# A change to a kernel

A Trainium2 kernel in raw Bass. Each change is traced through the code before it is run; then its result is given, and at the end why.

## The inputs

From the reference program:

~~~python
kernel_name = 'mk_lm_tower_d1_tok_ids512_r4_daef56'
~~~

The reference program's inputs, by name, type and shape:

~~~text
x: int32 [16, 256]
fside_BS_position: float32 [16, 256]
L0_tok_embeddings: float32 [3072, 128]
L0_tok_centers: float32 [3072]
L0_tok_log_variances: float32 [3072]
L0_attn_W_DQ: float32 [128, 64]
L0_attn_W_UQ: float32 [64, 256]
L0_attn_W_QR: float32 [64, 256]
L0_attn_W_DKV: float32 [128, 128]
L0_attn_W_UK: float32 [128, 64]
L0_attn_W_UV: float32 [128, 128]
L0_attn_W_KR: float32 [128, 64]
L0_attn_W_VR: float32 [128, 512]
L0_attn_W_O: float32 [512, 128]
L0_attn_q_ln_w: float32 [64]
L0_attn_kv_ln_w: float32 [128]
L0_attn_q_head_norm_w: float32 [64]
L0_attn_k_head_norm_w: float32 [64]
L0_ffn_w1: float32 [64, 128, 256]
L0_ffn_b1: float32 [64, 256]
L0_ffn_w2: float32 [64, 256, 128]
L0_ffn_b2: float32 [64, 128]
L0_ffn_router_w: float32 [128, 64]
L0_ffn_router_b: float32 [64]
~~~

## The kernel

This version passes the check below. Parts that the changes do not touch are left out, as marked.

~~~python
from contextlib import ExitStack
from dataclasses import dataclass
import numpy as np
import concourse.bass as bass
from concourse import mybir
F32 = mybir.dt.float32
F32R = mybir.dt.float32r
I32 = mybir.dt.int32
ACT = mybir.ActivationFunctionType
ALU = mybir.AluOpType
AX = mybir.AxisListType
P = 128
BATCH, SEQ, DIM = 16, 256, 128
TOKENS = BATCH * SEQ
TILES = TOKENS // P
# ... lines 16 to 27 left out
MASKED = -1.0e30
# ... lines 29 to 39 left out
BLOCKS = 24
HALVES = 2
SLOTS = 128
HALF_SLOTS = BLOCKS * SLOTS
HALF_TILES = TILES // HALVES
SLOT_TILES = HALVES * HALF_SLOTS // P
SPILL = HALVES * HALF_SLOTS
ROWS = SPILL + TOKENS
QUAD = 4
HRING = 3
LOADS_OF_HALF = HALF_SLOTS // P // QUAD
STORES_OF_HALF = LOADS_OF_HALF // HRING
# ... lines 52 to 54 left out
NH = HEADS + KV
LOW_AT, MIDDLE_AT, HIGH_AT = 34816, 53760, 135680
LATE_AT, TABLE_AT = 201984, 214272
def after(eng, sem, value):
    if not isinstance(value, int) or value > 0:
        eng.wait_ge(sem, value)
def hold(eng, sem, value):
    eng.wait_ge(sem, value)
    if not isinstance(value, int):
        eng.nop(nofuse=True)
def chain(eng, sem, done):
    count = [done]
    def mark(instruction):
        instruction.then_inc(sem, 1)
        count[0] = count[0] + 1
    def settle():
        hold(eng, sem, count[0])
    def link(instruction):
        mark(instruction)
        settle()
    return mark, settle, link
def chained(eng, sem, done):
    return chain(eng, sem, done)[2]
def repeat(eng, step, n, body=2):
# ... lines 79 to 85 left out
def lm_tower(nc, tok, pos, emb, centers, logvar, w_dq, w_uq, w_qr, w_dkv, w_uk, w_uv, w_kr, w_vr, w_o,
             q_ln, kv_ln, q_hn, k_hn, w1, b1, w2, b2, router_rev, router_b_rev, rope_cos, rope_sin, out):
    comb_rows = nc.dram_tensor("comb_rows", [EXPERTS, TOKENS], F32, kind="Internal").ap()
    by_slot = nc.dram_tensor("by_slot", [ROWS, P], F32, kind="Internal").ap()
    early_rows = nc.dram_tensor("early_rows", [HALF_SLOTS, DIM], F32, kind="Internal").ap()
    late_rows = nc.dram_tensor("late_rows", [HALF_SLOTS + TOKENS // HALVES, DIM], F32, kind="Internal").ap()
    mixed_rows = (early_rows, late_rows)
    with ExitStack() as whole:
        scattered = [whole.enter_context(nc.semaphore(f"scattered{k}")) for k in range(HALVES)]
        rows_back = [whole.enter_context(nc.semaphore(f"rows_back{q}")) for q in range(TILES // QUAD)]
        def keep(name, shape, dt=F32):
            return whole.enter_context(nc.sbuf_tensor(name, shape, dt))
        h = keep("h", [P, TILES, DIM])
        ident = keep("ident", [P, P])
# ... lines 100 to 102 left out
        ones = keep("ones", [P, P])
        with ExitStack() as attention:
            def part(name, shape, dt=F32):
                return attention.enter_context(nc.sbuf_tensor(name, shape, dt))
# ... lines 107 to 122 left out
            wsum = part("wsum", [P, TILES])
            rsum = part("rsum", [P, TILES])
            source = part("source", [P, TILES], I32)
            mixed = part("mixed", [P, HRING, QUAD, DIM])
            stored = [attention.enter_context(nc.semaphore(f"mixed_stored{k}")) for k in range(HRING)]
            w_loaded = attention.enter_context(nc.semaphore("w_loaded"))
            late_s = Place(nc, LATE_AT)("late_s", [P, SLOT_TILES // HALVES, P])
            late_in = [attention.enter_context(nc.semaphore(f"late_in{k}")) for k in range(LOADS_OF_HALF)]
            with ExitStack() as tower:
                flag = tower.enter_context(nc.sbuf_tensor("flag", [1, 1], I32))
                e = embed_buffers(nc, tower)
                npos = tower.enter_context(nc.sbuf_tensor("npos", [P, TILES], F32))
                def load_weights(sp):
                    return load_attention(sp, w, w_loaded, w_dq, w_uq, w_qr, w_dkv, w_uk, w_uv, w_kr, w_vr, w_o,
# ... lines 137 to 146 stand in the diff
                rms = mid.enter_context(nc.sbuf_tensor("rms", [P, TILES, NH], F32))
                qkn = mid.enter_context(nc.sbuf_tensor("qkn", [P, 2, NH, HD], F32))
                v_s = mid.enter_context(nc.sbuf_tensor("v_s", [P, 2, 2, KV * HD], F32))
                q_t = mid.enter_context(nc.sbuf_tensor("q_t", [P, 2, GROUP, P], F32))
                k_t = mid.enter_context(nc.sbuf_tensor("k_t", [P, 2, SEQ], F32))
                neg_max = mid.enter_context(nc.sbuf_tensor("neg_max", [P, 4, HEADS], F32))
                rowsum = mid.enter_context(nc.sbuf_tensor("rowsum", [P, 4, HEADS], F32))
                rinv = mid.enter_context(nc.sbuf_tensor("rinv", [P, 4, HEADS], F32))
                rms_ready = mid.enter_context(nc.semaphore("rms_ready"))
                res_added = mid.enter_context(nc.semaphore("res_added"))
                tile_copied = mid.enter_context(nc.semaphore("tile_copied"))
                low = Place(nc, LOW_AT)
                middle = Place(nc, MIDDLE_AT)
                high = Place(nc, HIGH_AT)
# ... lines 161 to 165 left out
                gelu_out = high("gelu_out", [P, 4, HIDDEN // P, GT])
                weighed = high("weighed", [P, 2, GT])
                y_sum = high("y_sum", [P, SWEEPS, GROUPS, GT])
                loader = ExpertLoads(f, comb_t, comb_rows, w1, b1, w2, b2)
# ... lines 170 to 177 stand in the diff
                route(block, router, qk_normed, y_ready, mv_copied, comb_t, comb_rows, f, loader)
                experts(nc, block, mid, middle, high, h, ident, x_hi, x_lo, f, loader, b_t, gelu_out, weighed, y_sum,
                        router, out)
def load_attention(sp, w, loaded, w_dq, w_uq, w_qr, w_dkv, w_uk, w_uv, w_kr, w_vr, w_o, q_ln, kv_ln, q_hn, k_hn,
                   rope_cos, rope_sin):
    def load(to, source):
        sp.dma_start(to, source).then_inc(loaded, 16)
# ... lines 185 to 212 left out
def embed_buffers(nc, ctx):
    def sb(name, shape):
        return ctx.enter_context(nc.sbuf_tensor(name, shape, F32))
# ... lines 216 to 220 left out
def slot_rows(half, i):
    first = half * HALF_SLOTS + i * QUAD * P
    return slice(first, first + QUAD * P)
def load_slots(sp, by_slot, half, gauss_s, slots_in):
    for i in range(LOADS_OF_HALF):
        sp.dma_start(gauss_s[:, i * QUAD:(i + 1) * QUAD, :],
                     by_slot[slot_rows(half, i), :].rearrange("(p s) d -> p s d", p=P)).then_inc(slots_in[i], 16)
def store_mixed(sp, mixed, rows, i, stored):
# ... lines 229 to 235 stand in the diff
        def sb(name, shape, dt=F32):
            return ctx.enter_context(nc.sbuf_tensor("b_" + name, shape, dt))
        def sem(name):
            handle = ctx.enter_context(nc.semaphore("b_" + name))
            numbers.append(handle.num)
            return handle
# ... lines 242 to 251 left out
        edge_diag = sb("edge_diag", [BLOCKS, 3, BLOCKS])
        zeros = sb("zeros", [P, P])
        earlier = sb("earlier", [P, P])
# ... lines 255 to 258 left out
        tokpos = sb("tokpos", [P, 3, TILES])
        own = sb("own", [P, BLOCKS, TILES])
# ... lines 261 to 273 left out
        top_a = sb("top_a", [P, QUAD, 8])
        top_b = sb("top_b", [P, TILES, 8])
# ... lines 276 to 281 stand in the diff
        gauss_s = sb("gauss_s", [P, SLOT_TILES // HALVES, P])
        gauss_t = sb("gauss_t", [P, 2, QUAD * P])
        ps_g = ctx.enter_context(nc.psum_tensor("b_ps_g", [P, 4, 512], F32))
        ps_a = ctx.enter_context(nc.psum_tensor("b_ps_a", [P, 512], F32))
        ps_b = ctx.enter_context(nc.psum_tensor("b_ps_b", [P, 512], F32))
        ps_turned = ctx.enter_context(nc.psum_tensor("b_ps_turned", [P, 512], F32))
# ... lines 288 to 301 left out
        edges_spread = sem("edges_spread")
# ... lines 303 to 306 left out
        counted = sem("counted")
# ... lines 308 to 315 left out
        slots_in = [sem(f"slots_in{k}") for k in range(LOADS_OF_HALF)]
        turned = sem("turned")
        copied = sem("copied")
# ... lines 319 to 324 stand in the diff
        def load_flag(eng, name):
            eng.wait_ge(flag_ready, 1)
            flag_of[name] = eng.value_load(flag[0:1, 0:1], min_val=0, max_val=P)
        block = ctx.enter_context(nc.Block(name="by_block"))
        bases_at = slice(0, BLOCKS * HALVES)
        edges_at = slice(bases_at.stop, bases_at.stop + 3 * BLOCKS)
        def of_tile(q, k):
            return ps_g[:, 2 * (q % 2) + k // 2, (k % 2) * 2 * P:(k % 2 + 1) * 2 * P]
        @block.sync
        def _(sp):
            sp.dma_start(tok_rows[:], tok.rearrange("b (t p) -> (b t) p", p=P)).then_inc(rows_in, 16)
            sp.dma_start(pos_rows[:], pos.rearrange("b (t p) -> (b t) p", p=P)).then_inc(rows_in, 16)
            sp.dma_start(tok_all[:], tok.rearrange("(a b) s -> a (b s)", a=1).broadcast_to([BLOCKS, TOKENS])
# ... lines 338 to 341 left out
            sp.dma_start(by_slot[0:SPILL, :].rearrange("(s p) d -> p s d", p=P),
                         zeros[:].unsqueeze(1).broadcast_to([P, SLOT_TILES, P])).then_inc(cleared, 16)
            sp.dma_start(table[:], emb.rearrange("(c p) d -> p c d", p=P)).then_inc(table_in, 16)
            load_weights(sp)
            for to, row in ((e["cent"], centers), (e["neg_prec"], logvar)):
                sp.dma_start(to[:], row.rearrange("(a n) -> a n", a=1).broadcast_to([P, CENTERS])
                             ).then_inc(wide_in, 16)
            sp.dma_start(mixed_rows[1][HALF_SLOTS:, :].rearrange("(t p) d -> p t d", p=P),
                         zeros[:].unsqueeze(1).broadcast_to([P, HALF_TILES, P])).then_inc(spare_cleared, 16)
            sp.wait_ge(scattered[0], 16 * HALF_TILES)
            load_slots(sp, by_slot, 0, gauss_s, slots_in)
# ... lines 353 to 360 stand in the diff
        def _(pool):
            pool.memset(ident[:], 0.0).then_inc(consts, 1)
            pool.memset(ones[:], 1.0).then_inc(consts, 1)
            pool.memset(zeros[:], 0.0).then_inc(consts, 1)
            pool.iota(block_col[:], pattern=[[0, 1]], base=0, channel_multiplier=1,
# ... lines 366 to 371 left out
            pool.affine_select(out=ident[:], in_=ident[:], compare_op=ALU.not_equal, fill=1.0, base=0,
                               pattern=[[-1, P]], channel_multiplier=1).then_inc(masks, 1)
            pool.affine_select(out=earlier[:], in_=ones[:], compare_op=ALU.is_gt, fill=0.0, base=0,
                               pattern=[[1, P]], channel_multiplier=-1).then_inc(masks, 1)
            pool.affine_select(out=goes_on[:].rearrange("p b (a t) -> p (b a) t", a=HALVES),
                               in_=ones[:, 0:1].unsqueeze(2).broadcast_to([P, BLOCKS * HALVES, HALF_TILES]),
                               compare_op=ALU.is_gt, fill=0.0, base=0,
                               pattern=[[0, BLOCKS * HALVES], [1, HALF_TILES]],
                               channel_multiplier=0).then_inc(masks, 1)
# ... lines 381 to 386 stand in the diff
                pool.wait_ge(chosen, t + 1)
                pool.indirect_dma_start(by_slot, bass.IndirectOffsetOnAxis(ap=dest[:, t:t + 1], axis=0),
                                        gauss[:, t, :], None).then_inc(scattered[t // HALF_TILES], 16)
            pool.drain()
            load_flag(pool, "pool")
        @block.scalar
        def _(act):
            act.wait_ge(blocks_in, 32)
            act.activation(block_exp[:], blocks[:, 1, :], ACT.Exp, scale=-1.0).then_inc(block_expd, 1)
            def squares(q):
                act.wait_ge(gathered, q + 1)
                if q >= 2:
                    act.wait_ge(z_ready, q - 1)
                for k in range(QUAD):
                    t = q * QUAD + k
                    last = act.activation(square[:, q % 2, k, :], of_tile(q, k)[:, 0:P], ACT.Square,
                                          bias=npos[:, t:t + 1])
                last.then_inc(squared, 1)
            def exponentials(q):
                act.wait_ge(z_ready, q + 1)
                act.activation(gauss[:, q * QUAD:(q + 1) * QUAD, :], z[:, q % 2], ACT.Exp).then_inc(gauss_ready, 1)
            def copy_turned(i):
                act.wait_ge(turned, i + 1)
                if i >= 2:
                    act.wait_ge(mixed_ready, i - 1)
                act.activation(gauss_t[:, i % 2], ps_turned[:], ACT.Copy).then_inc(copied, 1)
            def copy_mixed(i):
                act.wait_ge(mixed_ready, i + 1)
                if i >= HRING:
                    act.wait_ge(stored[i % HRING], 16 * (i // HRING))
                act.activation(mixed[:, i % HRING].rearrange("p s d -> p (s d)"), ps_mixed[:], ACT.Copy
# ... lines 418 to 430 stand in the diff
            load_flag(act, "act")
        @block.vector
        def _(dve):
            mark, settle, link = chain(dve, step_done, 0)
            def over_blocks(of_tiles):
                return of_tiles.unsqueeze(1).broadcast_to([P, BLOCKS, TILES])
            def over_tiles(of_blocks):
                return of_blocks.unsqueeze(2).broadcast_to([P, BLOCKS, TILES])
# ... lines 439 to 445 left out
            dve.scalar_tensor_tensor(out=abs_rows[:], in0=tok_f[:], scalar=CHR_JUMP, in1=pos_rows[:],
                                     op0=ALU.mult, op1=ALU.add).then_inc(abs_ready, 1)
# ... lines 448 to 450 left out
            dve.scalar_tensor_tensor(out=first_rows[:], in0=tok_f[:], scalar=float(SLOTS), in1=low_f[:],
                                     op0=ALU.mult, op1=ALU.add).then_inc(first_ready, 1)
# ... lines 453 to 457 left out
            dve.tensor_scalar(npos[:], ps_a[:, TILES:2 * TILES], -1.0, None, ALU.mult).then_inc(npos_ready, 1)
# ... lines 459 to 473 left out
            dve.tensor_reduce(counts[:], own[:].rearrange("p b (a t) -> p (b a) t", a=HALVES), AX.X, ALU.add
                              ).then_inc(counted, 1)
# ... lines 476 to 497 left out
            link(dve.tensor_tensor(slot[:], slot[:], spill[:], ALU.add))
            dve.tensor_copy(dest[:], slot[:])
            for k in range(HALVES):
                half = slice(k * HALF_TILES, (k + 1) * HALF_TILES)
                last = dve.tensor_scalar(source[:, half], slot[:, half], float(-k * HALF_SLOTS), float(HALF_SLOTS - 1),
# ... lines 503 to 508 stand in the diff
                    dve.wait_ge(gauss_ready, q - 1)
                for k in (0, 2):
# ... lines 511 to 524 left out
                for k in tiles:
                    t = q * QUAD + k
                    dve.scalar_tensor_tensor(out=gauss[:, t, :], in0=z[:, b, k, :],
# ... lines 528 to 543 stand in the diff
                                          op1=ALU.max))
            dve.tensor_reduce(doubts[:], doubt[:], AX.X, ALU.max).then_inc(doubts_ready, 1)
            dve.wait_ge(chosen, TILES)
            link(dve.reciprocal(rsum[:], wsum[:]))
# ... lines 548 to 551 left out
        def _(pe):
# ... lines 553 to 557 left out
            pe.transpose(ps_a[:, 2 * TILES:3 * TILES], first_rows[:], ident[0:TILES, 0:TILES]).then_inc(pos_turned, 1)
# ... lines 559 to 564 left out
                    last = pe.matmul(of_tile(q, k), is_block[:, t * P:(t + 1) * P],
                                     blocks[:].rearrange("b a j -> b (a j)"), start=True, stop=True)
                last.then_inc(gathered, 1)
            pe.wait_ge(blocks_ready, 1)
            gather(0)
            pe.wait_ge(edges_ready, 1)
            pe.matmul(ps_b[:, edges_at], ones[0:BLOCKS, :], edge_diag[:].rearrange("b a c -> b (a c)"), start=True,
                      stop=True).then_inc(edges_spread, 1)
            pe.wait_ge(counted, 1)
            pe.matmul(ps_b[:, bases_at], earlier[:], counts[:], start=True, stop=True).then_inc(based, 1)
            for q in range(1, QUADS):
                gather(q)
            def turn(i):
# ... lines 578 to 582 left out
            def mix(i):
                pe.wait_ge(copied, i + 1)
                after(pe, mixed_copied, i)
                for s in range(QUAD):
                    last = pe.matmul(ps_mixed[:, s * DIM:(s + 1) * DIM], gauss_t[:, i % 2, s * P:(s + 1) * P],
                                     table[:, i * QUAD + s, :], start=True, stop=True)
                last.then_inc(mixed_ready, 1)
            pe.wait_ge(table_in, 16)
            turn(0)
            for i in range(LOADS_OF_HALF):
                if i + 1 < LOADS_OF_HALF:
                    turn(i + 1)
                else:
                    pe.wait_ge(doubts_ready, 1)
                    pe.matmul(ps_a[0:1, 3 * TILES:3 * TILES + 1], doubts[:], ones[:, 0:1], start=True, stop=True
                              ).then_inc(flag_summed, 1)
                mix(i)
# ... lines 600 to 606 stand in the diff
    with ExitStack() as ctx:
        def sb(name, shape, dt=F32):
            return ctx.enter_context(nc.sbuf_tensor("g_" + name, shape, dt))
        def sem(name):
            return signals.enter_context(nc.semaphore("g_" + name))
# ... lines 612 to 616 left out
        wsum = sb("wsum", [P, RING])
        rsum = sb("rsum", [P, RING])
# ... lines 619 to 632 left out
        rows_out = sem("rows_out")
        def engine_program(eng, name, body):
            with eng.If(flag_of[name] > 0):
# ... lines 636 to 642 stand in the diff
                if in_range(t, TILES):
                    after(act, chosen, t - (RING - 1))
                    act.activation(z[:, r, :], cent[:], ACT.Square, bias=npos[:, bass.ds(t, 1)]).then_inc(squared, 1)
# ... lines 646 to 649 left out
            def copy_out(t, k):
                if in_range(t, TILES):
                    act.wait_ge(turned, t * PARTS + (k + 1))
                    after(act, product, (t - 1) * PARTS + (k + 1))
                    act.activation(gauss_t[:, k], ps_t[k][:], ACT.Copy).then_inc(copied, 1)
# ... lines 655 to 659 left out
            def body(act):
                act.activation(neg_prec[:], neg_prec[:], ACT.Exp, scale=-1.0).then_inc(prec_exp, 1)
                repeat(act, step, TILES, RING)
# ... lines 663 to 671 stand in the diff
            def step(t, r):
# ... lines 673 to 684 stand in the diff
            def select(t, r):
                link = chained(dve, sel_step, t * 5)
                hold(dve, gauss_ready, t + 1)
# ... lines 688 to 696 left out
            def step(t, r):
# ... lines 698 to 700 left out
                if in_range(done, TILES):
                    link = chained(dve, fin_step, done)
                    link(dve.reciprocal(rsum[:, ro:ro + 1], wsum[:, ro:ro + 1]))
                    dve.wait_ge(product, (done + 1) * PARTS)
                    dve.tensor_scalar(h[:, done, :], ps_h[:, ro % 2, 0:DIM], rsum[:, ro:ro + 1], None, ALU.mult
                                      ).then_inc(tile_done, 1)
# ... lines 707 to 712 stand in the diff
                dve.tensor_scalar(neg_prec[:], neg_prec[:], -0.5, None, ALU.mult).then_inc(prec, 1)
                repeat(dve, step, TILES, RING)
# ... lines 715 to 717 left out
        @block.tensor
        def _(pe):
# ... lines 720 to 739 left out
                    multiply(t - 1, (r - 1) % 2, k)
            def body(pe):
# ... lines 742 to 754 stand in the diff
    RES_COLS = C_COLS - C_KR
    KR_AT, RES_AT = slice(0, KV * DR), slice(KV * DR, RES_COLS)
    KV_COLS = KV * (DN + HD)
    SS_KV, SS_Q = 2 * P, 2 * P + QUAD
    with ExitStack() as ctx:
        def sb(name, shape, dt=F32):
            return ctx.enter_context(nc.sbuf_tensor("p_" + name, shape, dt))
        def sem(name):
            return signals.enter_context(nc.semaphore("p_" + name))
# ... lines 764 to 822 left out
        def both(n):
            first = tile_of(n)
# ... lines 825 to 827 left out
        def square(act, n):
            if in_range(n, TILES):
                act.wait_ge(roped, n + 2)
                after(act, head_sums, n - 2)
                act.activation(sq[:, n % 4:n % 4 + 2], qk[:, both(n)], ACT.Square).then_inc(squared, 2)
# ... lines 833 to 841 left out
        def head_means(dve, q):
            if in_range(q, QUADS):
                b = q % 2
                dve.wait_ge(head_sums, (q + 1) * QUAD)
                dve.scalar_tensor_tensor(out=hs[:, b, :, 0:HEADS], in0=hs[:, b, :, 0:HEADS], scalar=1.0 / HD,
                                         in1=eps_q[:, b].unsqueeze(2).broadcast_to([P, QUAD, HEADS]),
                                         op0=ALU.mult, op1=ALU.add)
                dve.tensor_scalar(hs[:, b, :, HEADS:NH], hs[:, b, :, HEADS:NH], 1.0 / HD, RMS_EPS, ALU.mult,
                                  ALU.add).then_inc(hs_ready, 1)
        def head_rms(dve, q):
            if in_range(q, QUADS):
                dve.wait_ge(h_rooted, q + 1)
# ... lines 854 to 873 stand in the diff
                if in_range(q, QUADS):
                    act.wait_ge(var_ready, q + 1)
                    act.activation(x_root[:, q % 2], var_eps[:, q % 2], ACT.Sqrt).then_inc(x_rooted, 1)
            def norm_x(q):
                if in_range(q, QUADS):
                    act.wait_ge(ln_ready, q + 1)
                    after(act, x_turned, q)
                    for k in range(QUAD):
                        last = act.activation(xn[:, k, :], h[:, q * QUAD + k, :], ACT.Identity,
                                              scale=rstd[:, q % 2, k:k + 1], bias=shift[:, q % 2, k:k + 1])
                    last.then_inc(x_normed, 1)
            def copy_x(q):
                if in_range(q, QUADS):
                    act.wait_ge(x_turned, q + 1)
                    act.activation(x_t[:, q % 2], ps_xkv[:], ACT.Copy).then_inc(x_copied, 1)
            def copy_c(q):
                if in_range(q, QUADS):
                    act.wait_ge(c_ready, q + 1)
                    after(act, ss_ready, q)
                    act.activation(ckv_sq[:], ps_xkv[:], ACT.Square)
                    act.activation(cq_sq[:], ps_cqs[:, 0:2 * P], ACT.Square)
                    act.activation(cq_t[:, q % 2], ps_cqs[:, 0:2 * P], ACT.Copy)
                    act.activation(ckv_t[:, q % 2], ps_xkv[:], ACT.Copy).then_inc(c_copied, 1)
            def root_kv(q):
                if in_range(q, QUADS):
                    act.wait_ge(kv_mean_ready, q + 1)
                    act.activation(kv_root[:], kv_mean[:], ACT.Sqrt).then_inc(kv_rooted, 1)
            def copy_tile(n):
                if in_range(n, TILES):
# ... lines 903 to 909 left out
                    act.wait_ge(res_added, n + 1)
                    act.activation(qk[:, t, HEADS:NH, 0:DN], k_nope, ACT.Copy, scale=rms_of)
                    act.activation(qk[:, t, HEADS:NH, DN:HD], k_rope, ACT.Copy)
                    act.activation(v_all[:, t, :], ps_rkv[:, b, RES_COLS:RES_COLS + KV_COLS][:, V_AT], ACT.Copy,
                                   scale=rms_of).then_inc(tile_copied, 1)
            def copy_late_turned(i):
                act.wait_ge(late_turned, i + 1)
                if i >= 2:
                    act.wait_ge(late_mixed, i - 1)
                act.activation(late_t[:, i % 2], ps_q[:, 1 + i % 2, :], ACT.Copy).then_inc(late_t_copied, 1)
            def copy_late_mixed(i):
                act.wait_ge(late_mixed, i + 1)
                act.wait_ge(stored[i % HRING], 16 * (STORES_OF_HALF + i // HRING))
                act.activation(mixed[:, i % HRING].rearrange("p s d -> p (s d)"), ps_rkv[:, 1 + i % 2, :], ACT.Copy
                               ).then_inc(late_copied, 1)
# ... lines 925 to 941 stand in the diff
                copy_c(s)
                root_heads(act, s - 2)
                copy_tile(first + 2)
                copy_tile(first + 3)
                root_x(s + 2)
                copy_x(s + 1)
# ... lines 948 to 952 left out
        def _(dve):
            mark, settle, link = chain(dve, dve_step, 0)
            def statistics(q):
                if in_range(q, QUADS):
                    b, at = q % 2, slice(q * QUAD, (q + 1) * QUAD)
                    dve.wait_ge(rows_back[q], 16 * QUAD)
# ... lines 959 to 985 left out
            def residual(n):
                if in_range(n, TILES):
                    t = tile_of(n)
                    dve.wait_ge(products, n + 1)
                    dve.scalar_tensor_tensor(out=h[:, t, :], in0=h[:, t, :], scalar=rsum[:, t:t + 1],
                                             in1=ps_rkv[:, n % SLOTS_OF, RES_AT], op0=ALU.mult, op1=ALU.add
                                             ).then_inc(res_added, 1)
            def rotate(n):
                if in_range(n, TILES):
# ... lines 995 to 999 left out
                    dve.wait_ge(tile_copied, n + 2)
# ... lines 1001 to 1005 left out
                    dve.tensor_tensor(pair[:, :, :, DN:HD], turned_cos[:], turned_sin[:], ALU.add).then_inc(roped, 2)
# ... lines 1007 to 1011 left out
            dve.wait_ge(w_loaded, 16 * LOADS_OF_ATTENTION)
# ... lines 1013 to 1028 left out
            for s in range(1, QUADS + 1):
                first = (s - 1) * QUAD
# ... lines 1031 to 1046 left out
        def _(pe):
            pe.wait_ge(w_loaded, 16 * LOADS_OF_ATTENTION)
# ... lines 1049 to 1052 left out
            def turn_late(i):
                pe.wait_ge(late_in[i], 16)
                after(pe, late_t_copied, i - 1)
                for s in range(QUAD):
                    last = pe.transpose(ps_q[:, 1 + i % 2, s * P:(s + 1) * P], late_s[:, i * QUAD + s, :], ident[:])
                last.then_inc(late_turned, 1)
            def mix_late(i):
                pe.wait_ge(late_t_copied, i + 1)
                after(pe, late_copied, i - 1)
                for s in range(QUAD):
# ... lines 1063 to 1068 stand in the diff
                                 stop=(j == GROUP - 1))
            last.then_inc(m_ready, 1)
            def turn_x(q):
                if in_range(q, QUADS):
                    pe.wait_ge(x_normed, q + 1)
                    after(pe, c_copied, q)
                    for k in range(QUAD):
                        last = pe.transpose(ps_xkv[:, k * P:(k + 1) * P], xn[:, k, :], ident[:])
                    last.then_inc(x_turned, 1)
            def latents(q):
                if in_range(q, QUADS):
                    pe.wait_ge(x_copied, q + 1)
                    after(pe, kv_mean_ready, q)
                    for g in range(2):
                        pe.matmul(ps_cqs[g * LQ:(g + 1) * LQ, 0:2 * P], w["latent"][:, C_Q:C_KV],
                                  x_t[:, q % 2, g * 2 * P:(g + 1) * 2 * P], start=True, stop=True)
                    pe.matmul(ps_xkv[:], w["latent"][:, C_KV:C_KR], x_t[:, q % 2], start=True, stop=True
                              ).then_inc(c_ready, 1)
            def sums(q):
                if in_range(q, QUADS):
                    pe.wait_ge(c_copied, q + 1)
                    for k in range(QUAD):
                        pe.matmul(ps_cqs[:, SS_KV + k:SS_KV + k + 1], ckv_sq[:, k * P:(k + 1) * P], ones[:, 0:1], start=True, stop=True)
                    for k in range(2):
                        last = pe.matmul(ps_cqs[:, SS_Q + k:SS_Q + k + 3:2], cq_sq[:, k * P:(k + 1) * P], halves[:],
                                         start=True, stop=True)
                    last.then_inc(ss_ready, 1)
            def pair(n):
                if in_range(n, TILES):
                    b = n // QUAD % 2
                    if n == 0:
                        pe.wait_ge(w_ready, 1)
                        pe.wait_ge(late_copied, LOADS_OF_HALF)
# ... lines 1102 to 1108 left out
                    for m in range(2):
                        k, slot = ORDER[(n + m) % QUAD], (n + m) % SLOTS_OF
                        at = slice(k * P, (k + 1) * P)
                        pe.matmul(ps_rkv[:, slot, 0:RES_COLS], x_t[:, b, at], w["latent"][:, W_RES], start=True,
# ... lines 1113 to 1126 stand in the diff
                pair(first + 2)
                sums(s)
                turn_x(s + 1)
        def last_head_sums(dve):
            sum_up(dve, TILES - 2)
            head_means(dve, QUADS - 1)
# ... lines 1133 to 1137 left out
def attend(nc, block, signals, h, ident, causal, w_out, k_scale, qk, v_all, rms, rms_ready, res_added, tile_copied, qkn, v_s, q_t,
# ... lines 1139 to 1142 left out
    with ExitStack() as ctx:
        def sb(name, shape, dt=F32):
            return ctx.enter_context(nc.sbuf_tensor(name, shape, dt))
        def sem(name):
            return signals.enter_context(nc.semaphore(name))
# ... lines 1148 to 1173 left out
        mixed = sem("mixed")
# ... lines 1175 to 1192 left out
        def _(act):
# ... lines 1194 to 1199 left out
            def copy_p(u, r, k):
                if in_range(u, UNITS):
                    act.wait_ge(p_turned, blocks_before(u, r) + k + 1)
                    act.activation(p_t[:, k], ps_p[:], ACT.Copy).then_inc(p_copied, 1)
# ... lines 1204 to 1519 left out
def routing(nc, signals, sb, lasting, ps_x, ps_l, ps_c, h, ident, ones_row, router_rev, router_b_rev, mv, rstd, x_hi,
            x_lo, comb_t, y_sum, f, b_t):
    QT = GT // P
    QUADS = TILES // QT
# ... lines 1524 to 1526 left out
    def sem(name):
        return signals.enter_context(nc.semaphore(name))
# ... lines 1529 to 1543 left out
    low = lasting("low", [P, QT, 8])
# ... lines 1545 to 1623 left out
    def copy_x(act, q):
        if in_range(q, QUADS):
            b = q % 2
            act.wait_ge(turned, q + 1)
            after(act, x_used, q - 1)
            act.activation(x_s[:, b], ps_x[b], ACT.Copy).then_inc(x_copied, 1)
            act.activation(x_hi[:, cols(q)], ps_x[b], ACT.Copy).then_inc(hi_ready, 1)
# ... lines 1631 to 1677 left out
    def choose_round(dve, q, n):
        taken, op = ROUNDS_OF_CHOICE[n]
        before = q * (2 * len(ROUNDS_OF_CHOICE) + 2)
        source = left if taken else neg_p(q)
# ... lines 1682 to 1697 left out
        before = q * (2 * rounds + 2)
# ... lines 1699 to 1713 left out
    def turn_x(pe, q):
        if in_range(q, QUADS):
            if q < ON_VECTOR:
                pe.wait_ge(normed, q + 1)
            else:
                pe.wait_ge(normed_late, q - ON_VECTOR + 1)
            after(pe, hi_ready, q - 1)
            for k in range(QT):
                last = pe.transpose(ps_x[q % 2][:, k * P:(k + 1) * P], xn[:, q % XN, k, :], ident[:])
            last.then_inc(turned, 1)
# ... lines 1724 to 1845 left out
def expert_buffers(nc, ctx, low, high):
    def sem(name):
        return ctx.enter_context(nc.semaphore(name))
# ... lines 1849 to 1859 left out
        "rows_out": sem("rows_out"),
# ... lines 1861 to 1894 left out
def experts(nc, block, signals, middle, high, h, ident, x_hi, x_lo, f, loader, b_t, gelu_out, weighed, y_sum, router,
            out):
    LAG = 4
    RING = LAG
# ... lines 1899 to 1907 left out
    with ExitStack() as ctx:
        def sem(name):
            return signals.enter_context(nc.semaphore(name))
# ... lines 1911 to 1926 left out
        stored = sem("stored")
# ... lines 1928 to 2045 left out
        def _(dve):
            def weigh(w, i, r):
                s, g, k = i * BODY + r, r % GROUPS, r // GROUPS
                S = w * STEPS + s
# ... lines 2050 to 2201 left out
~~~

## The check

Each version is built for the chip and then run in the instruction-level simulator with its race detector on. The run must end, and the outputs must be finite and agree with the reference within bounds. A version can fail by a data race, a semaphore race, a deadlock, NaN or inf, wrong values, a read of memory that it has not written, or a refusal by the build. The simulator fills memory that was never written with NaN and refuses most reads of bytes that still belong to an earlier tile. The race detector takes semaphore waits and drains, with what follows from them, as order. Queue order serves between TensorE's matmuls and transposes, except in the row-tile case below; on another engine it does not order a compute instruction's write after an earlier compute instruction's read, whatever the distance. It also counts as data races, when nothing orders them, two engines on one PSUM bank and 32-partition quadrant, reads included; two matmuls from different row tiles of one tiling mode into one bank and quadrant; and two Pool instructions in which different Q7 cores both read or both write the same 16 partitions, the cores being counted from each operand's start partition. A wait on an engine's compute instruction covers its earlier compute instructions. Most reads of SBUF or PSUM bytes last written under another tensor's name are refused, padding included.

## Change 1, to the kernel above

~~~diff
--- before.py
+++ after.py
@@ -137,10 +137,10 @@
                                           q_ln, kv_ln, q_hn, k_hn, rope_cos, rope_sin)
                 spent, flag_of = embed_by_block(nc, tok, pos, centers, logvar, emb, e, ident, ones, ones_row, causal,
                                                 npos, wsum, rsum, source, flag, by_slot, mixed, mixed_rows, stored,
-                                                scattered, late_s, late_in, load_weights)
+                                                scattered, load_weights)
                 block = attention.enter_context(nc.Block(name="tower"))
-                embed_general(nc, block, attention, e, h, ident, npos, wsum, rsum, source, mixed_rows, stored, flag_of,
-                              spent)
+                embed_general(nc, block, attention, e, h, ident, npos, wsum, rsum, source, mixed_rows, stored,
+                              rows_back, flag_of, spent)
             with ExitStack() as mid:
                 qk = mid.enter_context(nc.sbuf_tensor("qk", [P, TILES, NH, HD], F32))
                 v_all = mid.enter_context(nc.sbuf_tensor("v_all", [P, TILES, KV * HD], F32))
@@ -170,8 +170,8 @@
                 def make_router(ps_x, ps_l, ps_c):
                     return routing(nc, mid, Place(nc, middle.at), high, ps_x, ps_l, ps_c, h, ident, ones_row,
                                    router_rev, router_b_rev, mv, rstd, x_hi, x_lo, comb_t, y_sum, f, b_t)
-                last_heads = front(nc, block, mid, h, ident, ones, w, w_loaded, wsum, rsum, source, late_s, late_in,
-                                   e["table"], mixed, mixed_rows, stored, rows_back, qk, v_all, rms, rms_ready, res_added, tile_copied)
+                last_heads = front(nc, block, mid, h, ident, ones, w, w_loaded, wsum, rsum, source, by_slot, scattered,
+                                   late_s, late_in, e["table"], mixed, mixed_rows, stored, rows_back, qk, v_all, rms, rms_ready, res_added, tile_copied)
                 router, qk_normed, y_ready, mv_copied = attend(
                     nc, block, mid, h, ident, causal, w["out"], w["k_scale"], qk, v_all, rms, rms_ready, res_added,
                     tile_copied, qkn, v_s, q_t, k_t, neg_max, rowsum, rinv, mv, make_router, *last_heads)
@@ -229,7 +229,7 @@
     sp.dma_start(rows[slot_rows(0, i), :].rearrange("(p s) d -> p s d", p=P), mixed[:, i % HRING]
                  ).then_inc(stored[i % HRING], 16)
 def embed_by_block(nc, tok, pos, centers, logvar, emb, e, ident, ones, ones_row, causal, npos, wsum, rsum, source, flag,
-                   by_slot, mixed, mixed_rows, stored, scattered, late_s, late_in, load_weights):
+                   by_slot, mixed, mixed_rows, stored, scattered, load_weights):
     QUADS = TILES // QUAD
     table = e["table"]
     with ExitStack() as ctx:
@@ -276,6 +276,7 @@
         gauss = sb("gauss", [P, TILES, P])
         far = sb("far", [P, BLOCKS, TILES])
         beyond = sb("beyond", [P, BLOCKS, TILES])
+        edges_all = sb("edges_all", [P, 3 * BLOCKS])
         nearest = sb("nearest", [P, TILES])
         doubt = sb("doubt", [P, TILES])
         doubts = sb("doubts", [P, 1])
@@ -319,6 +320,9 @@
         mixed_ready = sem("mixed_ready")
         mixed_copied = sem("mixed_copied")
         doubts_ready = sem("doubts_ready")
+        edges_copied = sem("edges_copied")
+        far_step = sem("far_step")
+        far_ready = sem("far_ready")
         flag_summed = sem("flag_summed")
         flag_ready = sem("flag_ready")
         flag_of = {}
@@ -353,8 +357,6 @@
             for i in range(LOADS_OF_HALF):
                 sp.wait_ge(mixed_copied, i + 1)
                 store_mixed(sp, mixed, mixed_rows[0], i, stored)
-            sp.wait_ge(scattered[1], 16 * HALF_TILES)
-            load_slots(sp, by_slot, 1, late_s, late_in)
             sp.wait_ge(spare_cleared, 16)
             sp.wait_ge(wide_in, 32)
         @block.gpsimd
@@ -381,6 +383,22 @@
             pool.memset(ones_row[:], 1.0).then_inc(consts, 1)
             pool.affine_select(out=causal[:], in_=zeros[:], compare_op=ALU.is_ge, fill=MASKED, base=0,
                                pattern=[[-1, P]], channel_multiplier=1).then_inc(masks, 1)
+            mark, settle, link = chain(pool, far_step, 0)
+            low, high, weakest = (edges_all[:, k * BLOCKS:(k + 1) * BLOCKS].unsqueeze(2)
+                                  .broadcast_to([P, BLOCKS, TILES]) for k in range(3))
+            position = tokpos[:, 1, :].unsqueeze(1).broadcast_to([P, BLOCKS, TILES])
+            pool.wait_ge(edges_copied, 1)
+            pool.wait_ge(counted, 1)
+            mark(pool.tensor_tensor(far[:], low, position, ALU.subtract))
+            mark(pool.tensor_tensor(beyond[:], position, high, ALU.subtract))
+            settle()
+            mark(pool.tensor_scalar(far[:], far[:], 0.0, None, ALU.max))
+            link(pool.tensor_scalar(beyond[:], beyond[:], 0.0, None, ALU.max))
+            link(pool.tensor_tensor(far[:], far[:], beyond[:], ALU.add))
+            link(pool.tensor_tensor(far[:], far[:], far[:], ALU.mult))
+            mark(pool.tensor_tensor(far[:], far[:], weakest, ALU.mult))
+            link(pool.tensor_scalar(beyond[:], own[:], MASKED, None, ALU.mult))
+            pool.tensor_tensor(far[:], far[:], beyond[:], ALU.add).then_inc(far_ready, 1)
             pool.wait_ge(cleared, 16)
             pool.wait_ge(dest_ready, 1)
             for t in range(TILES):
@@ -418,13 +436,16 @@
                                ).then_inc(mixed_copied, 1)
             act.wait_ge(npos_ready, 1)
             squares(0)
-            for q in range(QUADS):
-                if q + 1 < QUADS:
-                    squares(q + 1)
-                else:
-                    copy_turned(0)
+            act.wait_ge(edges_spread, 1)
+            act.activation(edges_all[:], ps_b[:, edges_at], ACT.Copy).then_inc(edges_copied, 1)
+            for q in range(QUADS - 1):
+                squares(q + 1)
                 exponentials(q)
-            for i in range(LOADS_OF_HALF):
+            copy_turned(0)
+            copy_turned(1)
+            copy_mixed(0)
+            exponentials(QUADS - 1)
+            for i in range(1, LOADS_OF_HALF):
                 if i + 1 < LOADS_OF_HALF:
                     copy_turned(i + 1)
                 copy_mixed(i)
@@ -503,6 +524,9 @@
                                          ALU.add, ALU.min)
             last.then_inc(dest_ready, 1)
             for q in range(QUADS):
+                if q == 1:
+                    dve.wait_ge(far_ready, 1)
+                    mark(dve.tensor_reduce(nearest[:], far[:].rearrange("p b t -> p t b"), AX.X, ALU.max))
                 b, tiles = q % 2, range(QUAD)
                 dve.wait_ge(squared, q + 1)
                 if q >= 2:
@@ -528,16 +552,6 @@
                                              scalar=top_b[:, t, TOPK - 9:TOPK - 8], in1=gauss[:, t, :],
                                              op0=ALU.is_ge, op1=ALU.mult, accum_out=wsum[:, t:t + 1]
                                              ).then_inc(chosen, 1)
-            dve.wait_ge(edges_spread, 1)
-            low, high, weakest = (over_tiles(ps_b[:, edges_at][:, k * BLOCKS:(k + 1) * BLOCKS]) for k in range(3))
-            position = over_blocks(tokpos[:, 1, :])
-            dve.tensor_tensor(far[:], low, position, ALU.subtract)
-            link(dve.tensor_tensor(beyond[:], position, high, ALU.subtract))
-            link(dve.tensor_tensor(far[:], far[:], beyond[:], ALU.max))
-            link(dve.scalar_tensor_tensor(out=far[:], in0=far[:], scalar=0.0, in1=far[:], op0=ALU.max, op1=ALU.mult))
-            link(dve.tensor_tensor(far[:], far[:], weakest, ALU.mult))
-            link(dve.scalar_tensor_tensor(out=far[:], in0=own[:], scalar=MASKED, in1=far[:], op0=ALU.mult, op1=ALU.add))
-            link(dve.tensor_reduce(nearest[:], far[:].rearrange("p b t -> p t b"), AX.X, ALU.max))
             link(dve.tensor_tensor(nearest[:], nearest[:], top_b[:, :, TOPK - 8], ALU.max))
             link(dve.tensor_tensor(doubt[:], nearest[:], top_b[:, :, TOPK - 9], ALU.is_ge))
             link(dve.scalar_tensor_tensor(out=doubt[:], in0=held[:], scalar=1.0, in1=doubt[:], op0=ALU.is_lt,
@@ -600,7 +614,11 @@
             load_flag(pe, "pe")
     assert numbers == list(range(numbers[0], numbers[-1] + 1))
     return range(numbers[0], numbers[-1] + 1), flag_of
-def embed_general(nc, block, signals, e, h, ident, npos, wsum_out, rsum_out, source, mixed_rows, stored, flag_of, spent):
+def gather_rows(pool, h, t, source, mixed_rows, rows_back):
+    pool.indirect_dma_start(h[:, t, :], None, mixed_rows[t // HALF_TILES],
+                            bass.IndirectOffsetOnAxis(ap=source[:, t:t + 1], axis=0)).then_inc(rows_back[t // QUAD], 16)
+def embed_general(nc, block, signals, e, h, ident, npos, wsum_out, rsum_out, source, mixed_rows, stored, rows_back, flag_of,
+                  spent):
     RING = 4
     PC = CHUNKS // PARTS
     cent, neg_prec, table = (e[k] for k in ("cent", "neg_prec", "table"))
@@ -636,7 +654,7 @@
                 for k in range(HRING):
                     eng.wait_ge(stored[k], 16 * STORES_OF_HALF)
                 body(eng)
-                eng.wait_ge(rows_out, 32)
+                eng.wait_ge(rows_out, 16)
         @block.scalar
         def _(act):
             def square(t, r):
@@ -663,9 +681,8 @@
                 for t in range(TILES, TILES + 3):
                     step(t, t % RING)
                 act.wait_ge(tile_done, TILES)
-                for k, first in ((0, 0), (1, HALF_SLOTS)):
-                    act.dma_start(mixed_rows[k][first:first + HALF_TILES * P, :].rearrange("(t p) d -> p t d", p=P),
-                                  h[:, k * HALF_TILES:(k + 1) * HALF_TILES, :]).then_inc(rows_out, 16)
+                act.dma_start(mixed_rows[1][HALF_SLOTS:, :].rearrange("(t p) d -> p t d", p=P),
+                              h[:, HALF_TILES:, :]).then_inc(rows_out, 16)
             engine_program(act, "act", body)
         @block.gpsimd
         def _(pool):
@@ -673,12 +690,14 @@
                 pool.wait_ge(squared, t + 1)
                 pool.tensor_tensor(z[:, r, :], z[:, r, :], neg_prec[:], ALU.mult).then_inc(z_ready, 1)
             def body(pool):
-                for k, first in ((0, 0), (1, HALF_SLOTS)):
-                    pool.iota(source[:, k * HALF_TILES:(k + 1) * HALF_TILES], pattern=[[P, HALF_TILES]], base=first,
-                              channel_multiplier=1)
+                pool.iota(source[:, HALF_TILES:], pattern=[[P, HALF_TILES]], base=HALF_SLOTS, channel_multiplier=1)
                 pool.wait_ge(prec, 1)
                 repeat(pool, step, TILES, RING)
             pool.sem_clear(spent)
+            for k in range(HRING):
+                pool.wait_ge(stored[k], 16 * STORES_OF_HALF)
+            for t in range(HALF_TILES):
+                gather_rows(pool, h, t, source, mixed_rows, rows_back)
             engine_program(pool, "pool", body)
         @block.vector
         def _(dve):
@@ -707,6 +726,8 @@
                 if not isinstance(t, int) or t >= 3:
                     hold(dve, tile_done, t - 2)
             def body(dve):
+                for q in range(HALF_TILES // QUAD):
+                    dve.wait_ge(rows_back[q], 16 * QUAD)
                 dve.memset(wsum_out[:], 1.0)
                 dve.memset(rsum_out[:], 1.0)
                 dve.wait_ge(prec_exp, 1)
@@ -742,13 +763,12 @@
                 repeat(pe, step, TILES, RING)
                 step(TILES, 0)
             engine_program(pe, "pe", body)
-def front(nc, block, signals, h, ident, ones, w, w_loaded, wsum, rsum, source, late_s, late_in, table, mixed,
-          mixed_rows, stored, rows_back, qk, v_all, rms, rms_ready, res_added, tile_copied):
+def front(nc, block, signals, h, ident, ones, w, w_loaded, wsum, rsum, source, by_slot, scattered, late_s, late_in,
+          table, mixed, mixed_rows, stored, rows_back, qk, v_all, rms, rms_ready, res_added, tile_copied):
     QUADS = TILES // QUAD
     ORDER = (0, 2, 1, 3)
     SLOTS_OF = 3
     AHEAD = 3
-    LATE_BEHIND = LOADS_OF_HALF - 2
     half = DR // 2
     K_NOPE, V_AT = slice(0, KV * DN), slice(KV * DN, KV * (DN + HD))
     W_RES = slice(C_KR, C_COLS)
@@ -854,20 +874,19 @@
                 dve.reciprocal(rms[:, q * QUAD:(q + 1) * QUAD, :], h_root[:]).then_inc(rms_ready, 1)
         @block.sync
         def _(sp):
+            sp.wait_ge(scattered[1], 16 * HALF_TILES)
+            load_slots(sp, by_slot, 1, late_s, late_in)
             for i in range(LOADS_OF_HALF):
                 sp.wait_ge(late_copied, i + 1)
                 store_mixed(sp, mixed, mixed_rows[1], i, stored)
         @block.gpsimd
         def _(pool):
-            for t in range(TILES):
-                if t % HALF_TILES == 0:
-                    for k in range(HRING):
-                        pool.wait_ge(stored[k], 16 * STORES_OF_HALF * (t // HALF_TILES + 1))
-                if t % QUAD == 0 and t // QUAD >= AHEAD:
+            for k in range(HRING):
+                pool.wait_ge(stored[k], 16 * STORES_OF_HALF * HALVES)
+            for t in range(HALF_TILES, TILES):
+                if t % QUAD == 0:
                     pool.wait_ge(kv_mean_ready, t // QUAD - AHEAD + 1)
-                pool.indirect_dma_start(h[:, t, :], None, mixed_rows[t // HALF_TILES],
-                                        bass.IndirectOffsetOnAxis(ap=source[:, t:t + 1], axis=0)
-                                        ).then_inc(rows_back[t // QUAD], 16)
+                gather_rows(pool, h, t, source, mixed_rows, rows_back)
         @block.scalar
         def _(act):
             def root_x(q):
@@ -925,17 +944,24 @@
             act.activation(warm[:], wsum[:, 0:1], ACT.Sqrt)
             copy_late_turned(0)
             for i in range(LOADS_OF_HALF):
-                if i == LATE_BEHIND:
+                if i + 1 < LOADS_OF_HALF:
+                    copy_late_turned(i + 1)
+                copy_late_mixed(i)
+                if i == 1:
                     root_x(0)
                     norm_x(0)
-                if i + 1 < LOADS_OF_HALF:
-                    copy_late_turned(i + 1)
-                if i == LOADS_OF_HALF - 1:
+                if i == 2:
                     copy_x(0)
-                copy_late_mixed(i)
-            root_x(1)
-            norm_x(1)
-            for s in range(QUADS + 1):
+                if i == 3:
+                    copy_c(0)
+                if i == 4:
+                    root_x(1)
+                    norm_x(1)
+            copy_x(1)
+            root_kv(0)
+            root_x(2)
+            norm_x(2)
+            for s in range(1, QUADS + 1):
                 first = (s - 1) * QUAD
                 copy_tile(first)
                 copy_tile(first + 1)
@@ -1063,6 +1089,7 @@
                     last = pe.matmul(ps_rkv[:, 1 + i % 2, s * DIM:(s + 1) * DIM], late_t[:, i % 2, s * P:(s + 1) * P],
                                      table[:, i * QUAD + s, :], start=True, stop=True)
                 last.then_inc(late_mixed, 1)
+            turn_late(0)
             pe.wait_ge(vr_copied, 1)
             for j in range(GROUP):
                 last = pe.matmul(ps_rkv[:, 0, 0:DIM], vr_t[:, j, :], w["out"][:, j, :], start=(j == 0),
@@ -1113,14 +1140,18 @@
                                   stop=True)
                         pe.matmul(ps_rkv[:, slot, RES_COLS:RES_COLS + KV_COLS], ckv_t[:, b, at], w["kv"][:],
                                   start=True, stop=True).then_inc(products, 1)
-            turn_late(0)
             for i in range(LOADS_OF_HALF):
                 if i + 1 < LOADS_OF_HALF:
                     turn_late(i + 1)
-                else:
+                mix_late(i)
+                if i == 2:
                     turn_x(0)
-                mix_late(i)
-            for s in range(QUADS + 1):
+                if i == 3:
+                    latents(0)
+                if i == 4:
+                    sums(0)
+            turn_x(1)
+            for s in range(1, QUADS + 1):
                 first = (s - 1) * QUAD
                 pair(first)
                 latents(s)
~~~

### Trace

1. The hunks in order.
 - Call lists: `late_s`, `late_in` leave the block embedding. `rows_back` enters `embed_general`; `by_slot`, `scattered` enter `front`.
 - `edges_all` [P, 72] F32 is added (288 B per partition), with semaphores `edges_copied`, `far_step`, `far_ready`.
 - Sync: the half-1 `load_slots` moves to `front`.
 - Pool: the `far`/`beyond` arithmetic moves in from Vector.
 - Scalar: copies `ps_b[:, edges_at]` into `edges_all`; `copy_turned(0)`, `copy_turned(1)`, `copy_mixed(0)` go before the last exponentials.
 - Vector: `nearest` is reduced at q == 1; the old tail is removed, its `edges_spread` wait with it.
 - `gather_rows` is added; the first 16 tiles are gathered in `embed_general`; `rows_out` drops from 32 to 16.
 - `front`: late loads, the Pool gathers of tiles 16 to 31, and the Scalar and TensorE interleaving are redone.

2. Constants. HALF_SLOTS = 3072, LOADS_OF_HALF = 6, STORES_OF_HALF = 2, TILES = 32, HALF_TILES = 16, QUADS = 8. `late_s` is 24*128*4 = 12288 B from 201984, ending at 214272 = TABLE_AT. It keeps its address. Its loads still wait `scattered[1]` at 256, and `turn_late` waits `late_in[i]` at 16 before reading.

3. Is the new Scalar read of PSUM ordered against others on its bank? `ps_b` is [P, 512] F32, 2048 B per partition: one bank. `bases_at` is columns 0..47 and `edges_at` 48..119, disjoint columns of it. TensorE runs, all printed: `gather(0)`; wait `edges_ready`; matmul into `ps_b[:, edges_at]` raising `edges_spread`; `pe.wait_ge(counted, 1)`; matmul into `ps_b[:, bases_at]` raising `based`. Scalar runs `squares(0)`, `act.wait_ge(edges_spread, 1)`, then `act.activation(edges_all[:], ps_b[:, edges_at], ACT.Copy).then_inc(edges_copied, 1)`. The first matmul precedes the copy through `edges_spread`. The second matmul waits for `counted` only, which Vector raises.

4. Could `counted` itself come after the copy? Some of Vector's lines before it are left out. For it to help, Vector must wait on an increment that Scalar makes at or after the copy, or on another engine's that follows the copy. `edges_copied` is a new semaphore and its only added wait is Pool's. The next Scalar increment is `squared` from `squares(1)`, which needs `gathered` at 2. That comes from `gather(1)`, issued by TensorE after the bases matmul. Waiting for it before `counted` would lock up, so no such wait can sit there. Pool's `far_ready`, which does follow the copy, is waited by Vector only at q == 1, long after `counted`.

5. Could the copy instead come after the bases matmul? Scalar's earlier waits are `blocks_in`, `npos_ready`, `gathered` at 1 and `edges_spread`. `gathered` at 1 and `edges_spread` belong to TensorE instructions before that matmul. `npos_ready` is raised by Vector ahead of `counted` in its program. None covers the bases matmul. The two accesses are unordered both ways, on all four quadrants: ones[0:BLOCKS, :] and `earlier` both give 128 output partitions. The Trainium skill's PSUM page says a TensorE write and a ScalarE read of one bank and quadrant collide even at disjoint columns, raising `PSUM_COLLISION`. The removed Vector read sat in the tail of the same queue, after the base work. That order went with the move.

6. Pool arithmetic. `far = low - position` and `beyond = position - high` are both marked, then settled at 2. Each is clamped, and the link waits for 4. The sum, the square and the product with `weakest` follow; the product is marked, the write of `beyond` linked, and the last add raises `far_ready`. Every operand is SBUF, so Pool may read it. `own` is covered by `counted`, whose reduction reads it. Whether `tokpos` is complete by then lies in lines left out. Since at most one of the two clamped distances is positive where low <= high, the sum replaces the maximum.

7. Does the new wait at q == 1 lock Vector? Pool needs `edges_copied` and `counted`, both independent of q == 1. `dest_ready` is raised before the q loop, so Pool's later scatter wait also ends. The marked reduction of `nearest` is read much later, after a `link` on the same counter settles it.

8. Scalar in the block: `exponentials(6)` is done before `copy_turned(0)`, and half 0 needs `chosen` up to 16, from quads 0 to 3. `copy_turned(0)` and `copy_turned(1)` match `turn(0)`, `turn(1)`, and `mix(0)` needs `copied` at 1. Nothing there waits for the last exponentials, so the sequence moves on.

9. `stored` and the early gathers. The waits for 32 are met only by early stores: a late store of a ring slot follows `copy_late_mixed(i)`, which waits for 32 first. In the general path Vector waits `rows_back[0..3]` at 64 before writing `h`, ordering the gathers ahead. The iota touches `source[:, 16:]` while the gathers read columns 0 to 15. The single Scalar store makes `rows_out` 16, which matches the wait.

10. `front`, TensorE against Scalar. At i = 1 Scalar issues `norm_x(0)`; at i = 2 TensorE issues `turn_x(0)` and Scalar `copy_x(0)`; at i = 3 `latents(0)` and `copy_c(0)`; at i = 4 `sums(0)`, `root_x(1)`, `norm_x(1)`. After the loop `turn_x(1)` needs `x_normed` 2 and `c_copied` 1, both already issued. `turn_late(0)` now precedes the `vr_copied` wait; which banks the left-out setup uses decides that one, so it stays open.

11. Weighing. Step 3's pair is unordered on every schedule, and step 4 shows that no left-out line could order it before the matmul. It is met early, inside the block embedding, before any late-half work. The open points in steps 6 and 10 come second. The forecast is a data race on the `ps_b` bank between Scalar's edge copy and TensorE's bases matmul.

Verdict before the run: it fails with a data race (chance of passing: 6 in 100).

### Result

The version failed with a data race.

~~~text
PsumBankConflict: PSUM bank conflict (core 0): Activation READ(b_ps_b) and the earlier PE WRITE(b_ps_b) both use PSUM bank 5, partitions 0-31, and nothing orders them: the earlier instruction is PE instruction #9 and engine Activation is only synchronized with PE instructions through #8.
Prior Instruction I-703 :  PE Matmult wait:S[b_counted]>=1 out=[dt.float32@b_ps_b_set:[[512, 128], [1, 48]]] in=[dt.float32@b_counts_set:[[48, 128], [1, 48]], dt.float32@b_earlier_set:[[128, 128], [1, 128]]] start_tensor_calc=True stop_tensor_calc=True tile_size=(128, 128) tile_position=(0, 0)  update:S[b_based]++1
Current Instruction I-299 : ACT Activation wait:S[b_edges_spread]>=1 out=[dt.float32@b_edges_all_set:[[72, 128], [1, 72]]] in=[dt.float32@b_ps_b_set+48:[[512, 128], [1, 72]], 0, 1, 0] func=ActivationFunctionType.Copy  update:S[b_edges_copied]++1
~~~

## Trying a fix

Steps 3 to 5 found this: the message pairs PE #9 (I-703, `bases_at`) with Activation I-299 in bank 5, partitions 0-31, synchronized only through #8. The bases matmul must wait for `edges_copied`; holding the copy for `based` instead would leave it unordered against Vector's likely read of the bases.

~~~diff
--- before.py
+++ after.py
@@ -586,4 +586,5 @@
                       stop=True).then_inc(edges_spread, 1)
             pe.wait_ge(counted, 1)
+            pe.wait_ge(edges_copied, 1)
             pe.matmul(ps_b[:, bases_at], earlier[:], counts[:], start=True, stop=True).then_inc(based, 1)
             for q in range(1, QUADS):
~~~

The copy now ends before the bases matmul starts, and anything that waits for `based` follows both. No cycle arises: Scalar's copy needs `blocks_in`, `npos_ready`, `gathered` at 1 and `edges_spread`, all raised without the bases matmul. No count or space changes. The main risk is a fault hidden so far, in Pool's reading of `tokpos` or in the PSUM banks of the rearranged `front`, whose setup is partly left out. Chance of passing: 73 in 100.

The patched version passed the check.

The pass confirms that `pe.wait_ge(edges_copied, 1)` closes the bank conflict and brings no deadlock that the simulator finds; the patched version was not run on a chip. It cures the fault: the bases matmul now follows the copy. The work behind `based` now also waits for Scalar's copy. That Vector reads the bases from `ps_b` was a guess at left-out lines.

## Why change 1 failed

The rule, from the Trainium skill's PSUM page: two engines on one PSUM bank and 32-partition quadrant need an order, even at disjoint columns.

Before the change, Vector read the edges only after its q loop. Its `squared` waits there depend on `gathered` from later gathers, which TensorE issues after the bases matmul.

By the same page overlapping accesses raise `PSUM_COLLISION` on trn2 and the reader may get wrong data, so a run on a chip can go wrong; it was not run on one.

The trace in hindsight. The forecast was right; steps 3 to 5 decided it. The recounts agree: 3072 slots, 12288 bytes ending at 214272, columns 0..47 and 48..119. The `link` that step 7 says settles the `nearest` reduction before its read is not in the printed lines. Step 4 argued around left-out Vector lines, and the missing order that the check found bears it out. Steps 6 and 10 left `tokpos` and the `vr_copied` banks open; the patched version keeps those lines and passed the simulator, so neither was a second fault for the check.

To carry over. When a PSUM read moves to another engine or to another place in the program, list every access that other engines make to that bank and the same 32-partition quadrants, reads and disjoint columns included. Check that the reader's waits cover each of them or that it waits for the reader.
